# A change to a kernel

A Trainium2 kernel in raw Bass. Each change is traced through the code before it is run; then its result is given, and at the end why.

## The inputs

The reference program's inputs, by name, type and shape:

~~~text
x: float32 [32, 32, 512]
cond_128: float32 [32, 128]
fside_S_0: float32 [32]
L0_cond_weight: float32 [32, 8, 9]
L0_cond_c_weight: float32 [32, 128]
L0_ffn_w_gate: float32 [8, 170, 64]
L0_ffn_w_up: float32 [8, 170, 64]
L0_ffn_w_down: float32 [8, 64, 170]
L1_cond_W0: float32 [128, 128]
L1_cond_b0: float32 [128]
L1_cond_W1: float32 [128, 128]
L1_cond_b1: float32 [128]
L1_cond_W2: float32 [128, 8]
L1_cond_b2: float32 [8]
L1_cond_weight: float32 [8, 32, 32, 1]
L1_cond_bias_k: float32 [8, 32]
L1_ffn_gate_w: float32 [32, 512]
L1_ffn_expert_w: float32 [32, 512, 512]
L1_ffn_expert_b: float32 [32, 512]
~~~

## The kernel

This version passes the check below. Parts that the changes do not touch are left out, as marked.

~~~python
import concourse.bass as bass
from concourse import mybir
from contextlib import ExitStack
F32 = mybir.dt.float32
F32R = mybir.dt.float32r
BF16 = mybir.dt.bfloat16
I32 = mybir.dt.int32
U32 = mybir.dt.uint32
ALU = mybir.AluOpType
ACT = mybir.ActivationFunctionType
AX = mybir.AxisListType
P = 128
NB, CH, D = 32, 32, 512
TOK = NB * CH
NT = TOK // P
NPT = P // CH
R = D // P
TAPS = 9
QW = P + 2
OCT = 8
IN8, HID8, OUT8 = D // OCT, 170, D // OCT
OB = P // OCT
HC = -(-HID8 // OB)
HALF = TOK // 2
TPH = NT // 2
BW = HC * IN8
KC = 8
E = 32
DC = D // P
ONCE = 2
U = 10
NBUF = U + ONCE
EARLY = 3
LAG = 3
XU = 2
G0 = (E - ONCE) // U
CHUNKS = TOK // P
XMAX = 16
PADROW = 1 << 20
C_ID, C_IO, C_MK, C_TRI, C_THR, C_ONE = 0, 128, 160, 164, 196, 204
CF_W = C_ONE + P
B_UP, B_ONE = 0, P
CB_W = 2 * P
def build_adaln_ffn(nc, a):
    ctx = ExitStack()
    with ctx:
        def dram(name, shape, dt):
            return nc.dram_tensor(name, shape, dt, kind="Internal").ap()
# ... lines 49 to 52 left out
        def region(size):
            at = cur[0]
            cur[0] += -(-size // 32) * 32
            assert cur[0] <= nc.sbuf_usable_end, (cur[0], nc.sbuf_usable_end)
            return at
        def put(name, shape, dt, at):
            return nc.alloc_sbuf_tensor_at(name, shape, dt, offset=at)
        def own(name, shape, dt):
            n = 4 if dt != BF16 else 2
            for s in shape[1:]:
                n *= s
            return put(name, shape, dt, region(n))
        class Cursor:
            def __init__(self, at, size):
                self.at, self.end = at, at + size
            def put(self, name, shape, dt):
                n = 4 if dt != BF16 else 2
                for s in shape[1:]:
                    n *= s
                t = put(name, shape, dt, self.at)
                self.at += -(-n // 32) * 32
                assert self.at <= self.end, name
                return t
        MB = R * HC * P * 4
        YB = R * TOK * 4
# ... lines 78 to 94 left out
        yT = own("yT", [P, DC, P], F32)
# ... lines 96 to 116 left out
        wbuf = early[ONCE:] + early[:ONCE]
# ... lines 118 to 122 left out
        cbf = own("cbf", [P, CB_W], BF16)
        eb = own("eb", [E, D], F32)
        bd = own("bd", [P, NT, P], F32)
        gwt = own("gwt", [P, DC, E], F32)
        rec = own("rec", [P, NT, 2, 4], I32)
        rect = own("rect", [P, NBUF, 4], I32)
        amat = own("amat", [P, NT, E], BF16)
# ... lines 130 to 139 left out
        lg = own("lg", [P, E], F32)
        mx = own("mx", [P, 8], F32)
        ix = own("ix", [P, 8], U32)
        oh = own("oh", [P, 2, E], F32)
        gap = own("gap", [P, 1], F32)
        th = own("th", [P, 1], F32)
        comb = own("comb", [P, E], F32)
        junk = own("junk", [P, E], F32)
        sidf = own("sidf", [P, 2], F32)
        sid = own("sid", [P, NT, 2], I32)
        combT = own("combT", [E, P], F32)
        cnt = own("cnt", [E, 1], F32)
        more = own("more", [E, 1], F32)
        incl = own("incl", [E, 1], F32)
        before = own("before", [E, XMAX], F32)
        lst = own("lst", [1, 2 * XMAX + 1 + XMAX], F32)
        todo = own("todo", [1, 2 * XMAX + 1], I32)
        bank = [ctx.enter_context(nc.psum_tensor(f"bank{i}", [P, 512], F32)) for i in range(8)]
        CONV = bank[0:2]
        CBB = bank[2:4]
        PG, PU = bank[2:4], bank[5:7]
        PD = (bank[4], bank[7])
        G, UU, DN = bank[0:2], bank[2:4], bank[5:7]
        BY, BT = bank[4], bank[7]
        XT, RS = bank[0:2], bank[2:4]
        def sem(name):
            return ctx.enter_context(nc.semaphore(name))
        consts_in, conds_in, base_in, rest_in = (sem(s) for s in ("consts_in", "conds_in", "base_in", "rest_in"))
        xp_in = [sem(f"xp_in{g}") for g in range(NT)]
        acc_in = sem("acc_in")
        pads_in = sem("pads_in")
        w_in = [sem(f"w_in{b}") for b in range(NBUF)]
        dve_chain, act_chain = sem("dve_chain"), sem("act_chain")
        ctx_mm, diag_done, cb_mm, cb_done = (sem(s) for s in ("ctx_mm", "diag_done", "cb_mm", "cb_done"))
        h1_mm, h1_done, h2_mm, h2_done = (sem(s) for s in ("h1_mm", "h1_done", "h2_mm", "h2_done"))
        att_mm, att_max, att_exp, att_done = (sem(s) for s in ("att_mm", "att_max", "att_exp", "att_done"))
        attx_mm, attx_done, bd_done = (sem(s) for s in ("attx_mm", "attx_done", "bd_done"))
        asum_done, scale_mm, tern_done = (sem(s) for s in ("asum_done", "scale_mm", "tern_done"))
        pg_mm, pg_done, pu_mm, pu_done, pd_mm, pd_done = (sem(s) for s in ("pg_mm", "pg_done", "pu_mm", "pu_done", "pd_mm", "pd_done"))
        conv_mm, convt_done, y0hi_done, y0lo_done = (sem(s) for s in ("conv_mm", "convt_done", "y0hi_done", "y0lo_done"))
        g_mm, u_mm, silu_done, h_done, hhi_done, hlo_done = (sem(s) for s in ("g_mm", "u_mm", "silu_done", "h_done", "hhi_done", "hlo_done"))
        d_mm, acc_done = sem("d_mm"), sem("acc_done")
        y_mm, y_done, yt_mm, yt_done, lg_mm = (sem(s) for s in ("y_mm", "y_done", "yt_mm", "yt_done", "lg_mm"))
        y_stored = [sem(f"y_stored{i}") for i in range(2)]
        gap_done, th_done, choice_done, pos_mm, slots_done, combt_done, eb_mm, acc2_done = (
            sem(s) for s in ("gap_done", "th_done", "choice_done", "pos_mm", "slots_done", "combt_done", "eb_mm", "acc2_done"))
        recs_out = sem("recs_out")
        cnt_mm, more_done, incl_mm, before_done, list_mm, todo_done = (
            sem(s) for s in ("cnt_mm", "more_done", "incl_mm", "before_done", "list_mm", "todo_done"))
        rec_in = [sem(f"rec_in{b}") for b in range(NBUF)]
        yg_in = [sem(f"yg_in{b}") for b in range(NBUF)]
        res_out = sem("res_out")
        yg_zero, pool_steps = sem("yg_zero"), sem("pool_steps")
        xt_mm, xt_done, r_mm, res_done = (sem(s) for s in ("xt_mm", "xt_done", "r_mm", "res_done"))
        out_base = sem("out_base")
        ident = cf[:, C_ID:C_ID + P]
        iota = cf[:, C_IO:C_IO + E]
        bmask = cf[:, C_MK:C_MK + NPT]
        ones = cf[:, C_ONE:C_ONE + P]
        NCONST, NCOND, NREST = 5, 11, 5
        block = ctx.enter_context(nc.Block())
        def down_parts(g):
            return () if g < 2 else (g - 2,) if g < NT - 1 else range(NT - 3, OCT)
        def first_buffer(t):
            return U + t if t < ONCE else t - ONCE
        @block.sync
        def _(sp):
# ... lines 207 to 209 left out
            sp.dma_start(cf[:], a["cf"]).then_inc(consts_in, 16)
            sp.dma_start(xp[:, 0:NPT], a["xp"][:, 0:NPT]).then_inc(xp_in[0], 16)
            sp.dma_start(base[:], a["base"]).then_inc(base_in, 16)
            for g in range(1, NT):
                sp.dma_start(xp[:, NPT * g:NPT * (g + 1)], a["xp"][:, NPT * g:NPT * (g + 1)]).then_inc(xp_in[g], 16)
            sp.dma_start(acc[:], a["x"].rearrange("(j p) d -> p j d", p=P)).then_inc(acc_in, 16)
            sp.dma_start(slots.rearrange("(c p e) w -> p c (e w)", p=P, e=E),
                         a["pads"].unsqueeze(1).to_broadcast([P, CHUNKS + 1, 4 * E])).then_inc(pads_in, 16)
            def load_w(e, b):
                sp.dma_start(wbuf[b][:], a["w"][bass.ds(e, 1)].rearrange("a p c d -> p (a c) d")).then_inc(w_in[b], 16)
            def load_rec(chunk, e, b):
                sp.dma_start(rect[:, b], slots_v[bass.ds(chunk, 1), :, bass.ds(e, 1), :].rearrange("c p e w -> (c p) (e w)")).then_inc(rec_in[b], 16)
            for t in range(EARLY):
                load_w(t, first_buffer(t))
            def store_y(j):
                sp.wait_ge(y_done, j + 1)
                sp.dma_start(y_tab[P * j:P * (j + 1)], yv[:, j % 2]).then_inc(y_stored[j % 2], 16)
            def store_base(j):
                sp.wait_ge(acc2_done, j + 1)
                sp.dma_start(a["out"][P * j:P * (j + 1)], acc[:, j]).then_inc(out_base, 16)
            for j in range(NT):
                if j == TPH:
                    sp.wait_ge(u_mm, 2 * HC)
                    sp.wait_ge(g_mm, 2 * HC)
                    for t in range(EARLY, NBUF):
                        load_w(t, first_buffer(t))
                store_y(j)
                if j >= 1:
                    store_base(j - 1)
            store_base(NT - 1)
            sp.dma_start(a["out"][TOK:TOK + P], acc[:, 0]).then_inc(out_base, 16)
            sp.wait_ge(recs_out, 2 * NT * 16)
            for t in range(NBUF):
                load_rec(0, t, first_buffer(t))
            with sp.Fori(1, G0) as g:
                for u in range(U):
                    sp.wait_ge(r_mm, g * U + (ONCE + u - U + 1))
                    load_w(g * U + (ONCE + u), u)
                    sp.wait_ge(res_out, g * (16 * U) + 16 * (ONCE + u - U + 1))
# ... lines 249 to 258 left out
            with sp.If(bodies > 0):
                with sp.Fori(1, bodies + 1) as g:
                    for u in range(XU):
                        e = sp.value_load(todo[0:1, bass.ds(g * XU + u, 1)], min_val=0, max_val=E - 1)
                        c = sp.value_load(todo[0:1, bass.ds(g * XU + (u + XMAX), 1)], min_val=0, max_val=CHUNKS)
                        sp.wait_ge(r_mm, g * XU + (E + u - XU + 1))
                        load_w(e, u)
                        sp.wait_ge(res_out, g * (16 * XU) + 16 * (E + u - XU + 1))
                        load_rec(c, e, u)
            sp.wait_ge(res_out, bodies * (16 * XU) + 16 * (E + XU))
            sp.nop()
            sp.wait_ge(out_base, 16 * (NT + 1))
            sp.nop()
        @block.gpsimd
        def _(pool):
            for g in range(NT):
                pool.wait_ge(y0hi_done, g + 1)
                nc.gpsimd.tensor_tensor(y0lo[:, :, P * g:P * (g + 1)], convt[:, g % 2], y0hi[:, :, P * g:P * (g + 1)].bitcast(F32), ALU.subtract).then_inc(y0lo_done, 1)
            pool.wait_ge(pads_in, 16)
            pool.wait_ge(rest_in, NREST * 16)
            for j in range(NT):
                pool.wait_ge(slots_done, j + 1)
                for k in range(2):
                    pool.indirect_dma_start(out=slots, out_offset=bass.IndirectOffsetOnAxis(ap=sid[:, j, k:k + 1], axis=0),
                                            in_=rec[:, j, k], in_offset=None).then_inc(recs_out, 16)
            pool.wait_ge(d_mm, NT)
            for b in range(NBUF):
                nc.gpsimd.memset(yg[b][:], 0.0).then_inc(yg_zero, 1)
            pool.wait_ge(yg_zero, NBUF)
            for i in range(2):
                pool.wait_ge(y_stored[i], NT // 2 * 16)
            last_token, last_row = pool.to_reg(TOK - 1), pool.to_reg(TOK + P - 1)
            def gather(n, b, used=None):
                pool.wait_ge(rec_in[b], n * 16)
                if used is not None:
                    pool.wait_ge(xt_mm, used)
                pool.sem_inc(pool_steps, 1)
                pool.indirect_dma_start(out=yg[b][:], out_offset=None, in_=y_tab,
                                        in_offset=bass.IndirectOffsetOnAxis(ap=rect[:, b, 0:1].bitcast(U32), axis=0),
                                        bounds_check=last_token, oob_is_err=False).then_inc(yg_in[b], 16)
            def scatter(t, b):
                pool.wait_ge(res_done, t + 1)
                if not (isinstance(t, int) and t == 0):
                    pool.wait_ge(res_out, t * 16)
                pool.sem_inc(pool_steps, 1)
                pool.indirect_dma_start(out=a["out"], out_offset=bass.IndirectOffsetOnAxis(ap=rect[:, b, 1:2].bitcast(U32), axis=0),
                                        in_=res[b][:], in_offset=None, compute_op=ALU.add,
                                        bounds_check=last_row).then_inc(res_out, 16)
            for t in range(NBUF):
                gather(1, first_buffer(t))
                if t == LAG:
                    pool.wait_ge(out_base, 16 * (NT + 1))
                if t >= LAG:
                    scatter(t - LAG, first_buffer(t - LAG))
            with pool.Fori(1, G0) as g:
                for u in range(U):
                    gather(g + 1, u, g * U + (ONCE + u - U + 1))
                    scatter(g * U + (ONCE + u - LAG), (u - LAG) % U)
            for u in range(XU):
                gather(G0 + 1, u, E + u - U + 1)
                scatter(E + u - LAG, (E + u - LAG - ONCE) % U)
            for t in range(E + XU - LAG, E + XU):
                scatter(t, (t - ONCE) % U)
            pool.wait_ge(todo_done, 1)
            bodies = pool.value_load(todo[0:1, 2 * XMAX:2 * XMAX + 1], min_val=0, max_val=XMAX // XU - 1)
            with pool.If(bodies > 0):
                with pool.Fori(1, bodies + 1) as g:
                    for u in range(XU):
                        gather(g + (G0 + 1), u, g * XU + (E + u - XU + 1))
                    for u in range(XU):
                        scatter(g * XU + (E + u), u)
        @block.scalar
        def _(act):
            chain = [0]
            def link(ins):
                chain[0] += 1
                ins.then_inc(act_chain, 1)
                act.wait_ge(act_chain, chain[0])
# ... lines 337 to 343 left out
            for hm, bcol, h, hd in ((h1_mm, 0, h1, h1_done), (h2_mm, 1, h2, h2_done)):
                act.wait_ge(hm, 1)
                nc.scalar.activation(h[:], BY[:, NB * bcol:NB * (bcol + 1)], ACT.Gelu, bias=b01[:, bcol:bcol + 1]).then_inc(hd, 1)
                if bcol == 0:
                    act.wait_ge(base_in, 16)
# ... lines 349 to 353 left out
                    for h_ in range(2):
                        nc.scalar.activation(cb[:].rearrange("p n c -> p (n c)")[:, 512 * h_:512 * (h_ + 1)], CBB[h_][:], ACT.Copy).then_inc(cb_done, 1)
            act.wait_ge(att_max, 1)
            nc.scalar.activation(att[:], BY[0:NB, 64:64 + KC], ACT.Exp, bias=sm[:, 1:2], accum_out=sm[:, 2:3]).then_inc(att_exp, 1)
            def conv_hi(g):
                act.wait_ge(convt_done, g + 1)
                nc.scalar.activation(y0hi[:, :, P * g:P * (g + 1)], convt[:, g % 2], ACT.Copy).then_inc(y0hi_done, 1)
            def gate_table(k):
                act.wait_ge(pg_mm, k + 1)
                for h_ in range(2):
                    v = nc.scalar.activation(mg[:, 2 * h_:2 * h_ + 2, :, OB * k:OB * (k + 1)],
                                             PG[h_][:, 0:BW // 2].rearrange("p (r c o) -> p r c o", r=2, o=OB), ACT.Copy)
                v.then_inc(pg_done, 1)
            def down_table(k):
                act.wait_ge(pd_mm, k + 1)
                for h_, (c0, c1) in enumerate(((0, 6), (6, HC))):
                    v = nc.scalar.activation(md[:, c0:c1, OUT8 * k:OUT8 * (k + 1)],
                                             PD[h_][:, 0:(c1 - c0) * OUT8].rearrange("p (c o) -> p c o", o=OUT8), ACT.Copy)
                v.then_inc(pd_done, 1)
# ... lines 373 to 380 left out
            def silu(n):
                act.wait_ge(g_mm, n + 1)
                if n >= 2:
                    act.wait_ge(h_done, n - 1)
                nc.scalar.activation(stmp[:, n % 2], G[n % 2][:], ACT.Silu, scale=wsc[:, 0:1]).then_inc(silu_done, 1)
            def hid_hi(n):
                act.wait_ge(h_done, n + 1)
                nc.scalar.activation(hhi[:, n % HC], htmp[:, n % 2], ACT.Copy).then_inc(hhi_done, 1)
            def y_evac(j):
                act.wait_ge(y_mm, j + 1)
                if j == 0:
                    act.wait_ge(y0lo_done, NT)
                if j >= 2:
                    act.wait_ge(y_stored[j % 2], j // 2 * 16)
                    act.wait_ge(yt_mm, j - 1)
                nc.scalar.activation(yv[:, j % 2], BY[:], ACT.Identity, bias=aggb[:, j:j + 1]).then_inc(y_done, 1)
            def yt_evac(j):
                act.wait_ge(yt_mm, j + 1)
                if j >= 1:
                    act.wait_ge(lg_mm, j)
                nc.scalar.activation(yT[:].rearrange("p c t -> p (c t)"), BT[:], ACT.Copy).then_inc(yt_done, 1)
            def weight_tanh(j):
                act.wait_ge(gap_done, j + 1)
                nc.scalar.activation(th[:], gap[:], ACT.Tanh, scale=0.5).then_inc(th_done, 1)
            act.wait_ge(tern_done, 3)
            for half in range(2):
                for c in range(HC):
                    n = half * HC + c
                    silu(n)
                    if c >= 1:
                        hid_hi(n - 1)
                    if half == 1:
                        j = TPH - 1
                        if c == 0:
                            y_evac(j)
                        if c == 1:
                            yt_evac(j)
                        if c == 3:
                            weight_tanh(j)
                hid_hi(half * HC + HC - 1)
                for t in range(1, TPH + half):
                    j = half * TPH + t - 1
                    y_evac(j)
                    yt_evac(j)
                    weight_tanh(j)
            def evac(t, n, b, scattered=None):
                act.wait_ge(rec_in[b], n * 16)
                act.wait_ge(r_mm, t + 1)
                if scattered is not None:
                    act.wait_ge(res_out, scattered)
                nc.scalar.activation(res[b][:], RS[b % 2][:], ACT.Copy, scale=rect[:, b, 2:3].bitcast(F32)).then_inc(res_done, 1)
            for t in range(NBUF):
                evac(t, 1, first_buffer(t))
            with act.Fori(1, G0) as g:
# ... lines 435 to 445 left out
        def _(dve):
            chain = [0]
            def link(ins):
                chain[0] += 1
                ins.then_inc(dve_chain, 1)
                dve.wait_ge(dve_chain, chain[0])
            dve.wait_ge(consts_in, NCONST * 16)
            dve.wait_ge(ctx_mm, 1)
            nc.vector.tensor_tensor(diag[:], BT[0:NB, 0:CH].unsqueeze(1).to_broadcast([NB, NB, CH]),
                                    ident[0:NB, 0:NB].unsqueeze(2).to_broadcast([NB, NB, CH]), ALU.mult).then_inc(diag_done, 1)
            dve.wait_ge(scale_mm, 1)
            nc.vector.tensor_scalar(wsc[:], BT[:, 32:35], 1.0 / (OCT * HID8 * IN8), None, ALU.mult).then_inc(dve_chain, 1)
            chain[0] += 1
            dve.wait_ge(dve_chain, chain[0])
            nc.vector.tensor_scalar(thr[:], wsc[:], 0.5, None, ALU.mult).then_inc(dve_chain, 1)
            nc.vector.tensor_scalar(nthr[:], wsc[:], -0.5, None, ALU.mult).then_inc(dve_chain, 1)
            nc.vector.tensor_tensor(sud[:], wsc[:, 1:2], wsc[:, 2:3], ALU.mult).then_inc(dve_chain, 1)
            chain[0] += 3
            dve.wait_ge(dve_chain, chain[0])
            def quantize(m):
                link(nc.vector.tensor_scalar(low[:], base[:, m], nthr[:, m:m + 1], None, ALU.is_lt))
                nc.vector.scalar_tensor_tensor(tern[:, m], base[:, m], thr[:, m:m + 1], low[:], ALU.is_gt, ALU.subtract).then_inc(tern_done, 1)
                dve.wait_ge(tern_done, m + 1)
            def conv_evac(g):
                dve.wait_ge(conv_mm, g + 1)
                if g == 0:
                    dve.wait_ge(cb_done, 2)
                if g >= 2:
                    dve.wait_ge(y0hi_done, g - 1)
                    dve.wait_ge(y0lo_done, g - 1)
                nc.vector.tensor_tensor(convt[:, g % 2].rearrange("p r (n c) -> p r n c", c=CH),
                                        CONV[g % 2][:].rearrange("p (n r c) -> p r n c", n=NPT, c=CH),
                                        cb[:, NPT * g:NPT * (g + 1)].unsqueeze(1).to_broadcast([P, R, NPT, CH]), ALU.add).then_inc(convt_done, 1)
            def up_table(k):
                dve.wait_ge(pu_mm, k + 1)
                for h_ in range(2):
                    v = nc.vector.tensor_copy(mu[:, 2 * h_:2 * h_ + 2, :, OB * k:OB * (k + 1)],
                                              PU[h_][:, 0:BW // 2].rearrange("p (r c o) -> p r c o", r=2, o=OB))
                v.then_inc(pu_done, 1)
            quantize(0)
            quantize(1)
            for g in range(NT):
                conv_evac(g)
                up_table(g)
                if g == 0:
                    quantize(2)
                    dve.wait_ge(att_mm, 1)
                    link(nc.vector.reduce_max(sm[:, 0:1], BY[0:NB, 64:64 + KC], axis=AX.X))
                    nc.vector.tensor_scalar(sm[:, 1:2], sm[:, 0:1], -1.0, None, ALU.mult).then_inc(att_max, 1)
                    dve.wait_ge(att_exp, 1)
                    link(nc.vector.reciprocal(sm[:, 3:4], sm[:, 2:3]))
                    nc.vector.tensor_scalar(att[:], att[:], sm[:, 3:4], None, ALU.mult).then_inc(att_done, 1)
                if g == 1:
                    dve.wait_ge(attx_done, 1)
                    link(nc.vector.tensor_tensor(prod[:, 0:NT, :], attx[:], bkr[:].unsqueeze(1).to_broadcast([P, NT, KC]), ALU.mult))
                    link(nc.vector.tensor_reduce(aggb[:], prod[:, 0:NT, :], AX.X, ALU.add))
                if g >= 1:
                    for t in ((g - 1, NT - 1) if g == NT - 1 else (g - 1,)):
                        link(nc.vector.tensor_tensor(prod[:], wrep[:], attx[:, t].unsqueeze(1).to_broadcast([P, CH, KC]), ALU.mult))
                        link(nc.vector.tensor_reduce(aggt[:], prod[:], AX.X, ALU.add))
                        link(nc.vector.tensor_tensor(bd[:, t].rearrange("p (b o) -> p b o", b=NPT),
                                                     aggt[:].unsqueeze(1).to_broadcast([P, NPT, CH]),
                                                     bmask.unsqueeze(2).to_broadcast([P, NPT, CH]), ALU.mult))
            def hidden(n):
                dve.wait_ge(silu_done, n + 1)
                dve.wait_ge(u_mm, n + 1)
                if n >= 2:
                    dve.wait_ge(hhi_done, n - 1)
                    dve.wait_ge(hlo_done, n - 1)
                nc.vector.tensor_tensor(htmp[:, n % 2], UU[n % 2][:], stmp[:, n % 2], ALU.mult).then_inc(h_done, 1)
            def hid_lo(n):
                dve.wait_ge(hhi_done, n + 1)
                nc.vector.tensor_tensor(hlo[:, n % HC], htmp[:, n % 2], hhi[:, n % HC].bitcast(F32), ALU.subtract).then_inc(hlo_done, 1)
            def acc_evac(j):
                if j == 0:
                    dve.wait_ge(acc_in, 16)
                dve.wait_ge(d_mm, j + 1)
                nc.vector.scalar_tensor_tensor(acc[:, j], DN[j % 2][:], sud[:, 0:1], acc[:, j], ALU.mult, ALU.add).then_inc(acc_done, 1)
            def choose(j):
                dve.wait_ge(lg_mm, j + 1)
                link(nc.vector.max(mx[:], BY[:, 0:E]))
                nc.vector.tensor_tensor(gap[:], mx[:, 0:1], mx[:, 1:2], ALU.subtract).then_inc(gap_done, 1)
                link(nc.vector.max_index(ix[:], mx[:], BY[:, 0:E]))
                for k in range(2):
                    link(nc.vector.tensor_scalar(oh[:, k], iota, ix[:, k:k + 1], None, ALU.is_equal))
                link(nc.vector.tensor_tensor(amat[:, j], oh[:, 0], oh[:, 1], ALU.add))
            def weigh(j):
                dve.wait_ge(th_done, j + 1)
                for k, s in ((0, 0.5), (1, -0.5)):
                    link(nc.vector.tensor_scalar(rec[:, j, k, 2:3].bitcast(F32), th[:], s, 0.5, ALU.mult, ALU.add))
                link(nc.vector.tensor_scalar(comb[:], oh[:, 0], rec[:, j, 0, 2:3].bitcast(F32), None, ALU.mult))
                nc.vector.scalar_tensor_tensor(comb[:], oh[:, 1], rec[:, j, 1, 2:3].bitcast(F32), comb[:], ALU.mult, ALU.add).then_inc(choice_done, 1)
            def place(j):
                dve.wait_ge(pos_mm, j + 1)
                nc.vector.tensor_copy(combT[:], BY[0:E, 64:64 + P]).then_inc(combt_done, 1)
                link(nc.vector.scalar_tensor_tensor(lg[:], BY[:, E:2 * E], float(E), iota, ALU.mult, ALU.add))
                for k in range(2):
                    link(nc.vector.scalar_tensor_tensor(junk[:], iota, ix[:, k:k + 1], lg[:], ALU.is_equal, ALU.mult, accum_out=sidf[:, k:k + 1]))
                nc.vector.tensor_copy(sid[:, j], sidf[:]).then_inc(slots_done, 1)
                dve.wait_ge(slots_done, j + 1)
            def add_bias(j):
                dve.wait_ge(eb_mm, j + 1)
                nc.vector.tensor_tensor(acc[:, j], acc[:, j], BT[:], ALU.add).then_inc(acc2_done, 1)
            dve.wait_ge(rest_in, NREST * 16)
            for half in range(2):
                for c in range(HC):
                    n = half * HC + c
                    hidden(n)
                    if c >= 1:
                        hid_lo(n - 1)
                    if half == 1:
                        j = TPH - 1
                        if c == 2:
                            choose(j)
                        if c == 3:
                            weigh(j)
                        if c == 4:
                            place(j)
                        if c == 5:
                            add_bias(j)
                hid_lo(half * HC + HC - 1)
                acc_evac(half * TPH)
                for t in range(1, TPH + half):
                    j = half * TPH + t - 1
                    choose(j)
                    weigh(j)
                    place(j)
                    add_bias(j)
                    if t < TPH:
                        acc_evac(j + 1)
            def xt_evac(i, u, first=False):
                dve.wait_ge(xt_mm, i + 1)
                if not first:
                    dve.wait_ge(r_mm, i - 1)
                nc.vector.tensor_copy(xT[u % 2][:].rearrange("p c t -> p (c t)"), XT[u % 2][:]).then_inc(xt_done, 1)
            xt_evac(0, 0, True)
            xt_evac(1, 1, True)
            dve.wait_ge(cnt_mm, 1)
            link(nc.vector.tensor_copy(cnt[:], BY[0:E, 0:1]))
            nc.vector.tensor_scalar(junk[0:E, 0:8], cf[0:E, C_THR:C_THR + 8], cnt[:, 0:1], 0.0, ALU.is_lt, ALU.add, accum_out=more[:]).then_inc(more_done, 1)
            dve.wait_ge(incl_mm, 1)
            link(nc.vector.tensor_copy(incl[:], BY[0:E, 0:1]))
            nc.vector.tensor_scalar(before[:], iota[0:E, 0:XMAX], incl[:, 0:1], None, ALU.is_ge).then_inc(before_done, 1)
            dve.wait_ge(list_mm, 1)
            ends = lst[:, 2 * XMAX + 1:]
            link(nc.vector.tensor_copy(lst[:, 0:2 * XMAX + 1], BY[0:1, 0:2 * XMAX + 1]))
            link(nc.vector.tensor_scalar(ends, lst[:, 0:XMAX], float(E), None, ALU.is_ge))
            link(nc.vector.tensor_tensor(lst[:, 0:XMAX], lst[:, 0:XMAX], ends, ALU.subtract))
            link(nc.vector.scalar_tensor_tensor(lst[:, XMAX:2 * XMAX], iota[0:1, 0:XMAX], 1.0, lst[:, XMAX:2 * XMAX], ALU.add, ALU.subtract))
            link(nc.vector.scalar_tensor_tensor(junk[0:1, 0:XMAX], ends, float(CHUNKS), lst[:, XMAX:2 * XMAX], ALU.mult, ALU.max))
            link(nc.vector.tensor_copy(lst[:, XMAX:2 * XMAX], junk[0:1, 0:XMAX]))
            link(nc.vector.tensor_scalar(junk[0:1, 0:XMAX // XU - 1], cf[0:1, C_IO + XU:C_IO + XMAX:XU], lst[:, 2 * XMAX:2 * XMAX + 1], 0.0, ALU.is_lt, ALU.add,
                                         accum_out=lg[0:1, 0:1]))
            nc.vector.tensor_copy(todo[:, 2 * XMAX:2 * XMAX + 1], lg[0:1, 0:1]).then_inc(dve_chain, 1)
            chain[0] += 1
            link(nc.vector.tensor_copy(todo[:, 0:2 * XMAX], lst[:, 0:2 * XMAX]))
# ... lines 602 to 615 left out
        def _(pe):
# ... lines 617 to 619 left out
            mm(BT[0:NB, 0:CH], cond[:], cwt[:], start=True, stop=False)
            mm(BT[0:NB, 0:CH], ones[0:1, 0:NB], rows[:, 0:CH], start=False, stop=True).then_inc(ctx_mm, 1)
            mm(BY[:, 0:NB], w0s[:], cond[:], start=True, stop=True).then_inc(h1_mm, 1)
            pe.wait_ge(diag_done, 1)
            for h_ in range(2):
                v = mm(CBB[h_][:], ones[0:NB, :], diag[:].rearrange("b n c -> b (n c)")[:, 512 * h_:512 * (h_ + 1)], start=True, stop=True)
            v.then_inc(cb_mm, 1)
            def conv(g):
                pe.wait_ge(xp_in[g], 16)
                if g >= 2:
                    pe.wait_ge(convt_done, g - 1)
                for b in range(NPT):
                    for s in range(3):
                        v = mm(CONV[g % 2][:, P * b:P * (b + 1)], xp[:, NPT * g + b, s:s + P], wc[:, s], start=(s == 0), stop=(s == 2))
                v.then_inc(conv_mm, 1)
            def table(k, m, banks, made, used):
                if k >= 1:
                    pe.wait_ge(used, k)
                cut = BW // 2 if m < 2 else 6 * OUT8
                for h_, (c0, c1) in enumerate(((0, cut), (cut, BW))):
                    v = mm(banks[h_][:, 0:c1 - c0], perm[:, k], tern[:, m, c0:c1], start=True, stop=True)
                v.then_inc(made, 1)
            pe.wait_ge(asum_done, 3)
            mm(BT[:, 32:35], ones, asum[:], start=True, stop=True).then_inc(scale_mm, 1)
            pe.wait_ge(h1_done, 1)
            mm(BY[:, NB:2 * NB], w1s[:], h1[:], start=True, stop=True).then_inc(h2_mm, 1)
            conv(0)
            pe.wait_ge(h2_done, 1)
            mm(BY[0:NB, 64:64 + KC], h2[:], w2s[:], start=True, stop=False)
            mm(BY[0:NB, 64:64 + KC], ones[0:1, 0:NB], rows[:, CH:CH + KC], start=False, stop=True).then_inc(att_mm, 1)
            pe.wait_ge(cb_done, 2)
            for g in range(NT):
# ... lines 652 to 657 left out
                if g == 1:
                    pe.wait_ge(att_done, 1)
                    for t in range(NT):
                        v = mm(BT[:, 64 + KC * t:64 + KC * (t + 1)], sel[:, t], att[:], start=True, stop=True)
                    v.then_inc(attx_mm, 1)
                if g == 2:
# ... lines 664 to 668 left out
            pe.wait_ge(pu_done, OCT)
            def hidden(n, half):
                c = n % HC
                if n % HC == 0:
                    pe.wait_ge(y0hi_done, (half + 1) * TPH)
                    pe.wait_ge(y0lo_done, (half + 1) * TPH)
                for banks, tab, used, made in ((G, mg, silu_done, g_mm), (UU, mu, h_done, u_mm)):
                    if n >= 2:
                        pe.wait_ge(used, n - 1)
                    for r in range(R):
                        for part, y in enumerate((y0hi, y0lo)):
                            v = mm(banks[n % 2][:], tab[:, r, c], y[:, r, HALF * half:HALF * (half + 1)],
                                   start=(r == 0 and part == 0), stop=(r == R - 1 and part == 1))
                    v.then_inc(made, 1)
            def layer2_y(j):
                pe.wait_ge(acc_done, j + 1)
                if j >= 1:
                    pe.wait_ge(slots_done, j)
                mm(BY[:], bd[:, j], acc[:, j], start=True, stop=True).then_inc(y_mm, 1)
            def layer2_yt(j):
                pe.wait_ge(y_done, j + 1)
                if j >= 1:
                    pe.wait_ge(acc2_done, j)
                for c in range(DC):
                    v = nc.tensor.transpose(BT[:, P * c:P * (c + 1)], yv[:, j % 2, P * c:P * (c + 1)], ident)
                v.then_inc(yt_mm, 1)
            def layer2_logits(j):
                pe.wait_ge(yt_done, j + 1)
                for c in range(DC):
                    v = mm(BY[:, 0:E], yT[:, c], gwt[:, c], start=(c == 0), stop=(c == DC - 1))
                v.then_inc(lg_mm, 1)
            def layer2_positions(j):
                pe.wait_ge(choice_done, j + 1)
                for t in range(j):
                    mm(BY[:, E:2 * E], cbf[:, B_ONE:B_ONE + P], amat[:, t], start=(t == 0), stop=False)
                mm(BY[:, E:2 * E], cbf[:, B_UP:B_UP + P], amat[:, j], start=(j == 0), stop=True)
                nc.tensor.transpose(BY[0:E, 64:64 + P], comb[:], ident).then_inc(pos_mm, 1)
            def layer2_bias(j):
                pe.wait_ge(combt_done, j + 1)
                mm(BT[:], combT[:], eb[:], start=True, stop=True).then_inc(eb_mm, 1)
            layer2 = (layer2_y, layer2_yt, layer2_logits, layer2_positions, layer2_bias)
            def down(j, steps):
                half, t = divmod(j, TPH)
                if j >= 2:
                    pe.wait_ge(acc_done, j - 1)
                for c in range(HC):
                    if t == 0:
                        pe.wait_ge(hhi_done, half * HC + c + 1)
                        pe.wait_ge(hlo_done, half * HC + c + 1)
                    for part, h in enumerate((hhi, hlo)):
                        v = mm(DN[j % 2][:], h[:, c, P * t:P * (t + 1)], md[:, c], start=(c == 0 and part == 0), stop=(c == HC - 1 and part == 1))
                    if steps and c % 2 == 1:
                        layer2[c // 2](j - 1)
                v.then_inc(d_mm, 1)
            for half in range(2):
                for c in range(HC):
                    hidden(half * HC + c, half)
                    if half == 1 and c < len(layer2):
                        layer2[c](TPH - 1)
                pe.wait_ge(pd_done, OCT)
                for t in range(TPH):
                    down(half * TPH + t, t >= 1)
            for step in layer2:
                step(NT - 1)
            def transposes(t, n, b, first=False):
                pe.wait_ge(yg_in[b], n * 16)
                if not first:
                    pe.wait_ge(xt_done, t - 1)
                for c in range(DC):
                    v = nc.tensor.transpose(XT[b % 2][:, P * c:P * (c + 1)], yg[b][:, P * c:P * (c + 1)], ident)
                v.then_inc(xt_mm, 1)
            def product(t, n, b, first=False):
                pe.wait_ge(xt_done, t + 1)
                pe.wait_ge(w_in[b], n * 16)
                if not first:
                    pe.wait_ge(res_done, t - 1)
                for c in range(DC):
                    v = mm(RS[b % 2][:], xT[b % 2][:, c], wbuf[b][:, c], start=(c == 0), stop=(c == DC - 1))
                v.then_inc(r_mm, 1)
            transposes(0, 1, first_buffer(0), True)
            for j in range(NT):
                v = mm(BY[0:E, 0:1], amat[:, j], cbf[:, B_ONE:B_ONE + 1], start=(j == 0), stop=(j == NT - 1))
            v.then_inc(cnt_mm, 1)
            transposes(1, 1, first_buffer(1), True)
            product(0, 1, first_buffer(0), True)
            pe.wait_ge(more_done, 1)
            mm(BY[0:E, 0:1], cf[0:E, C_TRI:C_TRI + E], more[:], start=True, stop=True).then_inc(incl_mm, 1)
            pe.wait_ge(before_done, 1)
            mm(BY[0:1, 0:XMAX], ones[0:E, 0:1], before[:], start=True, stop=True)
            mm(BY[0:1, XMAX:2 * XMAX], more[:], before[:], start=True, stop=True)
            mm(BY[0:1, 2 * XMAX:2 * XMAX + 1], more[:], ones[0:E, 0:1], start=True, stop=True).then_inc(list_mm, 1)
            for t in range(2, NBUF):
                transposes(t, 1, first_buffer(t))
# ... lines 762 to 781 left out
def layouts(i):
# ... lines 783 to 802 left out
    def hidden_pad(w, axis):
        shape = list(w.shape)
        shape[axis] = HC * OB
        p = np.zeros(shape, f)
        p[tuple(slice(0, n) for n in w.shape)] = w
        return p
# ... lines 809 to 820 left out
    out["wrep"] = np.tile(i["L1_cond_weight"][..., 0].transpose(2, 1, 0), (NPT, 1, 1))
    out["bkr"] = np.tile(i["L1_cond_bias_k"].T, (NPT, 1))
# ... lines 823 to 825 left out
    def bf16_bits(v):
        return (np.ascontiguousarray(v).view(np.uint32) >> 16).astype(np.uint16)
# ... lines 828 to 831 left out
    S = np.zeros((OCT, OCT, OCT), f)
    S[0, 0, 0] = 1
    for n in range(1, OCT):
        S[0, n, n] = S[n, 0, n] = 1
        S[n, n, 0] = -1
# ... lines 837 to 868 left out
def kernel(**inputs):
    import numpy as np
    import concourse.bacc as bacc
    from concourse.bass_utils import run_bass_kernel_spmd
    arrays = layouts({k: np.asarray(v) for k, v in inputs.items()})
    nc = bacc.Bacc("TRN2", target_bir_lowering=False, num_devices=1)
    a = {k: nc.dram_tensor(f"in_{k}", v.shape, mybir.dt.from_np(v.dtype), kind="ExternalInput").ap() for k, v in arrays.items()}
    a["out"] = nc.dram_tensor("out", (TOK + P, D), F32, kind="ExternalOutput").ap()
    build_adaln_ffn(nc, a)
    r = run_bass_kernel_spmd(nc, [{f"in_{k}": v for k, v in arrays.items()}], core_ids=[0])
    return r.results[0]["out"][0:TOK].reshape(NB, CH, D)
~~~

## The check

Each version is built for the chip and then run in the instruction-level simulator with its race detector on. The run must end, and the outputs must be finite and agree with the reference within bounds. A version can fail by a data race, a semaphore race, a deadlock, NaN or inf, wrong values, a read of memory that it has not written, or a refusal by the build. The simulator fills memory that was never written with NaN and refuses most reads of bytes that still belong to an earlier tile.

## Change 1, to the kernel above

~~~diff
--- before.py
+++ after.py
@@ -31,7 +31,7 @@
 U = 10
 NBUF = U + ONCE
 EARLY = 3
-LAG = 3
+LAG = 5
 XU = 2
 G0 = (E - ONCE) // U
 CHUNKS = TOK // P
@@ -162,6 +162,10 @@
         G, UU, DN = bank[0:2], bank[2:4], bank[5:7]
         BY, BT = bank[4], bank[7]
         XT, RS = bank[0:2], bank[2:4]
+        def LG(j):
+            return DN[0] if j == TPH - 1 else G[0]
+        def PS(j):
+            return DN[0] if j in (TPH - 2, TPH - 1) else UU[0]
         def sem(name):
             return ctx.enter_context(nc.semaphore(name))
         consts_in, conds_in, base_in, rest_in = (sem(s) for s in ("consts_in", "conds_in", "base_in", "rest_in"))
@@ -189,7 +193,7 @@
         rec_in = [sem(f"rec_in{b}") for b in range(NBUF)]
         yg_in = [sem(f"yg_in{b}") for b in range(NBUF)]
         res_out = sem("res_out")
-        yg_zero, pool_steps = sem("yg_zero"), sem("pool_steps")
+        yg_zero, pool_steps, sp_steps = sem("yg_zero"), sem("pool_steps"), sem("sp_steps")
         xt_mm, xt_done, r_mm, res_done = (sem(s) for s in ("xt_mm", "xt_done", "r_mm", "res_done"))
         out_base = sem("out_base")
         ident = cf[:, C_ID:C_ID + P]
@@ -216,7 +220,9 @@
             sp.dma_start(slots.rearrange("(c p e) w -> p c (e w)", p=P, e=E),
                          a["pads"].unsqueeze(1).to_broadcast([P, CHUNKS + 1, 4 * E])).then_inc(pads_in, 16)
             def load_w(e, b):
-                sp.dma_start(wbuf[b][:], a["w"][bass.ds(e, 1)].rearrange("a p c d -> p (a c) d")).then_inc(w_in[b], 16)
+                for h_ in range(2):
+                    sp.dma_start(wbuf[b][:, 2 * h_:2 * h_ + 2],
+                                 a["w"][bass.ds(e, 1), :, 2 * h_:2 * h_ + 2].rearrange("a p c d -> p (a c) d")).then_inc(w_in[b], 16)
             def load_rec(chunk, e, b):
                 sp.dma_start(rect[:, b], slots_v[bass.ds(chunk, 1), :, bass.ds(e, 1), :].rearrange("c p e w -> (c p) (e w)")).then_inc(rec_in[b], 16)
             for t in range(EARLY):
@@ -227,16 +233,18 @@
             def store_base(j):
                 sp.wait_ge(acc2_done, j + 1)
                 sp.dma_start(a["out"][P * j:P * (j + 1)], acc[:, j]).then_inc(out_base, 16)
-            for j in range(NT):
-                if j == TPH:
+            for half in range(2):
+                for t in range(TPH):
+                    store_y(half * TPH + t)
+                    if t >= 2:
+                        store_base(half * TPH + t - 2)
+                for t in range(TPH - 2, TPH):
+                    store_base(half * TPH + t)
+                if half == 0:
                     sp.wait_ge(u_mm, 2 * HC)
                     sp.wait_ge(g_mm, 2 * HC)
                     for t in range(EARLY, NBUF):
                         load_w(t, first_buffer(t))
-                store_y(j)
-                if j >= 1:
-                    store_base(j - 1)
-            store_base(NT - 1)
             sp.dma_start(a["out"][TOK:TOK + P], acc[:, 0]).then_inc(out_base, 16)
             sp.wait_ge(recs_out, 2 * NT * 16)
             for t in range(NBUF):
@@ -266,9 +274,8 @@
                         sp.wait_ge(res_out, g * (16 * XU) + 16 * (E + u - XU + 1))
                         load_rec(c, e, u)
             sp.wait_ge(res_out, bodies * (16 * XU) + 16 * (E + XU))
-            sp.nop()
+            sp.sem_inc(sp_steps, 1)
             sp.wait_ge(out_base, 16 * (NT + 1))
-            sp.nop()
         @block.gpsimd
         def _(pool):
             for g in range(NT):
@@ -410,19 +417,25 @@
                     if c >= 1:
                         hid_hi(n - 1)
                     if half == 1:
-                        j = TPH - 1
                         if c == 0:
-                            y_evac(j)
-                        if c == 1:
-                            yt_evac(j)
+                            y_evac(TPH - 1)
                         if c == 3:
-                            weight_tanh(j)
+                            yt_evac(TPH - 1)
+                        if c == 6:
+                            weight_tanh(TPH - 1)
                 hid_hi(half * HC + HC - 1)
-                for t in range(1, TPH + half):
-                    j = half * TPH + t - 1
-                    y_evac(j)
-                    yt_evac(j)
-                    weight_tanh(j)
+                for t in range(1, TPH):
+                    j = half * TPH + t
+                    y_evac(j - 1)
+                    if t >= 2:
+                        weight_tanh(j - 2)
+                    yt_evac(j - 1)
+                if half == 0:
+                    weight_tanh(TPH - 2)
+            y_evac(NT - 1)
+            weight_tanh(NT - 2)
+            yt_evac(NT - 1)
+            weight_tanh(NT - 1)
             def evac(t, n, b, scattered=None):
                 act.wait_ge(rec_in[b], n * 16)
                 act.wait_ge(r_mm, t + 1)
@@ -523,9 +536,9 @@
                 nc.vector.scalar_tensor_tensor(acc[:, j], DN[j % 2][:], sud[:, 0:1], acc[:, j], ALU.mult, ALU.add).then_inc(acc_done, 1)
             def choose(j):
                 dve.wait_ge(lg_mm, j + 1)
-                link(nc.vector.max(mx[:], BY[:, 0:E]))
+                link(nc.vector.max(mx[:], LG(j)[:, 0:E]))
                 nc.vector.tensor_tensor(gap[:], mx[:, 0:1], mx[:, 1:2], ALU.subtract).then_inc(gap_done, 1)
-                link(nc.vector.max_index(ix[:], mx[:], BY[:, 0:E]))
+                link(nc.vector.max_index(ix[:], mx[:], LG(j)[:, 0:E]))
                 for k in range(2):
                     link(nc.vector.tensor_scalar(oh[:, k], iota, ix[:, k:k + 1], None, ALU.is_equal))
                 link(nc.vector.tensor_tensor(amat[:, j], oh[:, 0], oh[:, 1], ALU.add))
@@ -537,8 +550,8 @@
                 nc.vector.scalar_tensor_tensor(comb[:], oh[:, 1], rec[:, j, 1, 2:3].bitcast(F32), comb[:], ALU.mult, ALU.add).then_inc(choice_done, 1)
             def place(j):
                 dve.wait_ge(pos_mm, j + 1)
-                nc.vector.tensor_copy(combT[:], BY[0:E, 64:64 + P]).then_inc(combt_done, 1)
-                link(nc.vector.scalar_tensor_tensor(lg[:], BY[:, E:2 * E], float(E), iota, ALU.mult, ALU.add))
+                nc.vector.tensor_copy(combT[:], PS(j)[0:E, 64:64 + P]).then_inc(combt_done, 1)
+                link(nc.vector.scalar_tensor_tensor(lg[:], PS(j)[:, E:2 * E], float(E), iota, ALU.mult, ALU.add))
                 for k in range(2):
                     link(nc.vector.scalar_tensor_tensor(junk[:], iota, ix[:, k:k + 1], lg[:], ALU.is_equal, ALU.mult, accum_out=sidf[:, k:k + 1]))
                 nc.vector.tensor_copy(sid[:, j], sidf[:]).then_inc(slots_done, 1)
@@ -554,25 +567,38 @@
                     if c >= 1:
                         hid_lo(n - 1)
                     if half == 1:
-                        j = TPH - 1
                         if c == 2:
-                            choose(j)
+                            place(TPH - 2)
                         if c == 3:
-                            weigh(j)
-                        if c == 4:
-                            place(j)
+                            add_bias(TPH - 2)
                         if c == 5:
-                            add_bias(j)
+                            choose(TPH - 1)
+                        if c == 6:
+                            weigh(TPH - 1)
+                        if c == 8:
+                            place(TPH - 1)
+                        if c == 10:
+                            add_bias(TPH - 1)
                 hid_lo(half * HC + HC - 1)
-                acc_evac(half * TPH)
-                for t in range(1, TPH + half):
-                    j = half * TPH + t - 1
-                    choose(j)
-                    weigh(j)
-                    place(j)
-                    add_bias(j)
-                    if t < TPH:
-                        acc_evac(j + 1)
+                for t in range(TPH):
+                    j = half * TPH + t
+                    if t >= 2:
+                        choose(j - 2)
+                        weigh(j - 2)
+                        place(j - 2)
+                        add_bias(j - 2)
+                    acc_evac(j)
+                if half == 0:
+                    choose(TPH - 2)
+                    weigh(TPH - 2)
+            choose(NT - 2)
+            weigh(NT - 2)
+            place(NT - 2)
+            choose(NT - 1)
+            weigh(NT - 1)
+            add_bias(NT - 2)
+            place(NT - 1)
+            add_bias(NT - 1)
             def xt_evac(i, u, first=False):
                 dve.wait_ge(xt_mm, i + 1)
                 if not first:
@@ -680,56 +706,88 @@
                             v = mm(banks[n % 2][:], tab[:, r, c], y[:, r, HALF * half:HALF * (half + 1)],
                                    start=(r == 0 and part == 0), stop=(r == R - 1 and part == 1))
                     v.then_inc(made, 1)
-            def layer2_y(j):
+            issued = {"yt": 0, "bias": 0}
+            def y(j):
                 pe.wait_ge(acc_done, j + 1)
                 if j >= 1:
-                    pe.wait_ge(slots_done, j)
+                    pe.wait_ge(y_done, j)
                 mm(BY[:], bd[:, j], acc[:, j], start=True, stop=True).then_inc(y_mm, 1)
-            def layer2_yt(j):
+            def bank_read():
+                if issued["yt"]:
+                    pe.wait_ge(yt_done, issued["yt"])
+                if issued["bias"]:
+                    pe.wait_ge(acc2_done, issued["bias"])
+            def yt(j):
                 pe.wait_ge(y_done, j + 1)
-                if j >= 1:
-                    pe.wait_ge(acc2_done, j)
+                bank_read()
                 for c in range(DC):
                     v = nc.tensor.transpose(BT[:, P * c:P * (c + 1)], yv[:, j % 2, P * c:P * (c + 1)], ident)
                 v.then_inc(yt_mm, 1)
-            def layer2_logits(j):
+                issued["yt"] += 1
+            def logits(j):
                 pe.wait_ge(yt_done, j + 1)
+                if j >= 1:
+                    pe.wait_ge(choice_done, j)
+                if j == TPH - 1:
+                    pe.wait_ge(slots_done, j)
                 for c in range(DC):
-                    v = mm(BY[:, 0:E], yT[:, c], gwt[:, c], start=(c == 0), stop=(c == DC - 1))
+                    v = mm(LG(j)[:, 0:E], yT[:, c], gwt[:, c], start=(c == 0), stop=(c == DC - 1))
                 v.then_inc(lg_mm, 1)
-            def layer2_positions(j):
+            def positions(j):
                 pe.wait_ge(choice_done, j + 1)
+                if j >= 1:
+                    pe.wait_ge(slots_done, j)
                 for t in range(j):
-                    mm(BY[:, E:2 * E], cbf[:, B_ONE:B_ONE + P], amat[:, t], start=(t == 0), stop=False)
-                mm(BY[:, E:2 * E], cbf[:, B_UP:B_UP + P], amat[:, j], start=(j == 0), stop=True)
-                nc.tensor.transpose(BY[0:E, 64:64 + P], comb[:], ident).then_inc(pos_mm, 1)
-            def layer2_bias(j):
+                    mm(PS(j)[:, E:2 * E], cbf[:, B_ONE:B_ONE + P], amat[:, t], start=(t == 0), stop=False)
+                mm(PS(j)[:, E:2 * E], cbf[:, B_UP:B_UP + P], amat[:, j], start=(j == 0), stop=True)
+                nc.tensor.transpose(PS(j)[0:E, 64:64 + P], comb[:], ident).then_inc(pos_mm, 1)
+            def bias(j):
                 pe.wait_ge(combt_done, j + 1)
+                bank_read()
                 mm(BT[:], combT[:], eb[:], start=True, stop=True).then_inc(eb_mm, 1)
-            layer2 = (layer2_y, layer2_yt, layer2_logits, layer2_positions, layer2_bias)
-            def down(j, steps):
+                issued["bias"] += 1
+            L = TPH - 1
+            beside_hidden = {0: (y, L), 1: (positions, L - 1), 2: (yt, L), 3: (bias, L - 1), 4: (logits, L), 7: (positions, L), 9: (bias, L)}
+            def beside_down(j):
+                t = j % TPH
+                return {**({1: (y, j - 1), 4: (yt, j - 1), 8: (logits, j - 1)} if t >= 1 else {}),
+                        **({6: (positions, j - 2), 10: (bias, j - 2)} if t >= 2 else {})}
+            def down(j):
                 half, t = divmod(j, TPH)
                 if j >= 2:
                     pe.wait_ge(acc_done, j - 1)
+                if j == TPH:
+                    pe.wait_ge(slots_done, TPH)
+                steps = beside_down(j)
                 for c in range(HC):
                     if t == 0:
                         pe.wait_ge(hhi_done, half * HC + c + 1)
                         pe.wait_ge(hlo_done, half * HC + c + 1)
                     for part, h in enumerate((hhi, hlo)):
                         v = mm(DN[j % 2][:], h[:, c, P * t:P * (t + 1)], md[:, c], start=(c == 0 and part == 0), stop=(c == HC - 1 and part == 1))
-                    if steps and c % 2 == 1:
-                        layer2[c // 2](j - 1)
-                v.then_inc(d_mm, 1)
+                    if c == HC - 1:
+                        v.then_inc(d_mm, 1)
+                    if c in steps:
+                        step, tile = steps[c]
+                        step(tile)
             for half in range(2):
                 for c in range(HC):
+                    if half == 1 and c == 1:
+                        pe.wait_ge(choice_done, TPH - 1)
                     hidden(half * HC + c, half)
-                    if half == 1 and c < len(layer2):
-                        layer2[c](TPH - 1)
+                    if half == 1 and c in beside_hidden:
+                        step, tile = beside_hidden[c]
+                        step(tile)
                 pe.wait_ge(pd_done, OCT)
                 for t in range(TPH):
-                    down(half * TPH + t, t >= 1)
-            for step in layer2:
-                step(NT - 1)
+                    down(half * TPH + t)
+            y(NT - 1)
+            positions(NT - 2)
+            yt(NT - 1)
+            logits(NT - 1)
+            bias(NT - 2)
+            positions(NT - 1)
+            bias(NT - 1)
             def transposes(t, n, b, first=False):
                 pe.wait_ge(yg_in[b], n * 16)
                 if not first:
@@ -739,7 +797,7 @@
                 v.then_inc(xt_mm, 1)
             def product(t, n, b, first=False):
                 pe.wait_ge(xt_done, t + 1)
-                pe.wait_ge(w_in[b], n * 16)
+                pe.wait_ge(w_in[b], n * 32)
                 if not first:
                     pe.wait_ge(res_done, t - 1)
                 for c in range(DC):
~~~

### Trace

1. Hunks in order.
 - `LAG` goes 3→5, which changes Pool gather/scatter interleaving on `yg`, `res`, `rect`.
 - `LG(j)` and `PS(j)` are new: logits in bank0 (bank5 for tile 3), positions in bank2 (bank5 for tiles 2 and 3).
 - `sp_steps` is a new semaphore.
 - `load_w` becomes two DMAs, 32 counts per load.
 - SP store order is rewritten, and the final nops go.
 - ACT and DVE layer-2 schedules are rewritten.
 - `choose` and `place` read `LG`/`PS`.
 - PE steps `y`, `yt`, `logits`, `positions`, `bias` get new waits and places, and `d_mm` is incremented before the c=10 step.
 - `product` waits `n * 32`.
 Constants: NT=8, TPH=4, HC=11, L=3, NBUF=12, U=10, G0=3.

2. LAG. The prologue scatters 0..6. The loop at g=1,u=0 gives `scatter(7, (0-5)%10=5)`; tile 7 was gathered into `first_buffer(7)=5`. The loop ends at g=2,u=9 with 26. Then come 27 and 28 in buffers 5 and 6, then `range(29, 34)` in buffers 7,8,9,0,1; tiles 32 and 33 sit in 0 and 1. Could the longer lag starve a buffer? Gather 12+u needs rec load 12+u, which needs `res_out` for scatter 2+u; scatters to 6+u are already issued. Gather 32 needs scatter 22 at most, with 26 issued. No cycle. Scatter 0 still follows the `out_base` wait, now at t=5. The ACT loop's `scattered` arguments are left out; evac reuses a buffer ten tiles back, well behind a lag of 5.

3. `load_w`. Halves write `wbuf[b][:, 0:2]` and `[:, 2:4]`, together the four chunks; the `(a c)` group has a of size 1, as before. Two DMAs share `w_in[b]`. The Trainium skill's DMA page warns that a partial count proves nothing when DMAs share a semaphore. Here every printed wait is `n * 32`, the full total, and the next load into b is issued only after `r_mm` shows the previous product done. A wait cannot be met by another load's increments.

4. SP order. Half 0 is y0, y1, y2, base0, y3, base1, base2, base3, then `u_mm`/`g_mm` 22, loads, y4, y5, y6, base4, and so on. Does ACT wait for a store stuck behind base3? `y_evac(4)` needs `y_stored[0]` at 32, from y0 and y2; `y_evac(5)` needs 32 from y1 and y3. Both precede base3. `y_evac(6)` needs y4, behind base3, which needs `add_bias(3)` at DVE c=10 of half 1; that needs no ACT step later than c=10. Weight loads come later than before, never earlier. The `sp_steps` increment is waited on by nobody.

5. Half 0 on PE. down(1): y(0), yt(0), logits(0) into bank0. Last reader of bank0 is silu(10); down(0) waited `hhi_done` 11, which follows `h_done` 11 and `silu_done` 11. Bank2's reader hidden(10) is covered by the same chain. `y(0)` writes bank4, released by `pd_done` 8.
 down(2): y(1), yt(1), positions(0), logits(1), bias(0). DVE runs acc_evac(0), acc_evac(1), choose(0), weigh(0), place(0), add_bias(0), acc_evac(2). weigh(0) needs tanh(0), which ACT issues after y_evac(1); y(1) needs only `acc_done` 2 and `y_done` 1. positions(0) at c=6 then meets `choice_done` 1. add_bias(0) needs bias(0) at c=10, whose `bank_read` waits `yt_done` 2; met by yt_evac(1), whose `lg_mm` 1 is past. acc_evac(2) follows, and down(3)'s y(2) waits `acc_done` 3. No cycle.
 down(3) repeats with tiles 2 and 1. DVE ends with choose(2), weigh(2); ACT's extra `weight_tanh(TPH - 2)` supplies `th_done` 3.

6. Half 1 beside hidden. hidden(11) uses banks 1 and 3. Before hidden(12) overwrites banks 0 and 2, `pe.wait_ge(choice_done, TPH - 1)` orders choose(2)'s reads of bank0; weigh(2) also follows place(1)'s `slots_done` wait, covering bank2. positions(2) at c=1 writes bank5: its reader acc_evac(2) is ordered by `acc_done` 3 in y(2). place(2) at DVE c=2 reads it. yt(3) at c=2 waits `yt_done` 3, `acc2_done` 2.
 bias(2) at c=3 waits `yt_done` 4. ACT gives that at c=3 after silu(14) and hid_hi(13); these need `g_mm` 15 (hidden(14), issued before the bias) and `h_done` 14 (DVE c=2). DVE's place(2) needs positions(2), already issued. This meets.
 logits(3) at c=4 writes bank5 after `slots_done` 3; the combT copy of the same bank was seen through `combt_done` 3 in bias(2). choose(3) c=5, tanh c=6, weigh c=6, positions(3) PE c=7 after `choice_done` 4, place c=8, bias(3) PE c=9 after `acc2_done` 3, add_bias c=10. Each consumer stands at a later c than its producer, or later in the same c.

7. down(4) writes bank5: is place(3) finished? `pe.wait_ge(slots_done, TPH)` gives 4. It covers choose(3) too. down(5..7) match half 0; bank0 and bank2 were released by `hhi_done` 22.

8. Tail. PE: y7, pos6, yt7, logits7, bias6, pos7, bias7. ACT: y7, tanh6, yt7, tanh7. DVE: choose6, weigh6, place6, choose7, weigh7, add6, place7, add7.
 pos6 needs weigh6, which needs tanh6 after y_evac(7), after y(7): met. y(7) needs acc_evac(7), behind add_bias(5), whose bias(5) is at down(7) c=10; acc_evac(7) needs `d_mm` 8, incremented before that step. logits7 needs yt_evac(7): met. choose7 is ahead of add6, and bias6 comes after logits7 on PE: met. pos7 waits `choice_done` 8, `slots_done` 7. bias7 waits `acc2_done` 7.

9. Single-copy tiles. `ix` and `oh`: choose(j+1) always comes after place(j), including 2→3 and 6→7. `gap`: choose(7) follows weigh(6), which waited tanh6. `comb`: weigh(7) follows place(6)'s `pos_mm` 7. `combT`: place(7) follows add_bias(6), which waited `eb_mm` 7, so the matmul had read it. `yT`: yt_evac waits `lg_mm` j. `yv`: `yt_mm` j-1 and the store wait are kept.

10. Removed wait: `y` used `slots_done`, now `y_done` j. BY has no other layer-2 user, so that is enough. BT is shared by yt and bias. The `issued` counters equal the real reads due: before yt(4), `yt_done` 4 and `acc2_done` 4.

11. Handover to experts. transposes(0) writes bank0 (`first_buffer(0)=10`), which choose(7) read; `choice_done` 8 was waited in positions(7). product(0) writes bank2, which place(7) read; it waits `xt_done` 1, issued after DVE's `slots_done` 8 wait. cnt's matmul in BY follows `y_done` 8.

12. Accumulation bits. logits(3) and positions(2)/(3) share bank5, and a start clears the whole bank's bits on the quadrants it writes. The groups are issued one after another, none left open, and down's groups are closed there; steps inside down use other banks. The local `y` in `hidden` shadows only inside that function.

13. Weighing: no fault found. The riskiest new access is the bank5 sharing among down, logits(3) and positions(2)/(3), closed by `slots_done, j` in logits, `choice_done, j + 1` in positions and `slots_done, TPH` in down(4). Remaining risk lies in the left-out aliasing and loop lines. The forecast is a pass.

Verdict before the run: it passes the check (chance of passing: 88 in 100).

### Result

The version passed the check.

## Why change 1 passed

A near version failed with a data race:

~~~text
PsumBankConflict: PSUM bank conflict (core 0): DVE READ(bank0) and the earlier PE WRITE(bank0) both use PSUM bank 0, partitions 0-31, and nothing orders them: the earlier instruction is PE instruction #419 and engine DVE is only synchronized with PE instructions through #411.
Prior Instruction I-2801 :  PE Matmult out=[dt.float32@bank0_set:[[512, 128], [1, 32]]] in=[dt.float32@gwt_125_set+96:[[128, 128], [1, 32]], dt.float32@yT_60_set+384:[[512, 128], [1, 128]]] start_tensor_calc=False stop_tensor_calc=True tile_size=(128, 128) tile_position=(0, 0)  update:S[lg_mm]++1
[cut]
~~~

From that version to this one:

~~~diff
--- before.py
+++ after.py
@@ -166,5 +166,5 @@
             return DN[0] if j == TPH - 1 else G[0]
         def PS(j):
-            return DN[0] if j in (TPH - 2, TPH - 1) else G[0]
+            return DN[0] if j in (TPH - 2, TPH - 1) else UU[0]
         def sem(name):
             return ctx.enter_context(nc.semaphore(name))
@@ -729,4 +729,6 @@
                 if j >= 1:
                     pe.wait_ge(choice_done, j)
+                if j == TPH - 1:
+                    pe.wait_ge(slots_done, j)
                 for c in range(DC):
                     v = mm(LG(j)[:, 0:E], yT[:, c], gwt[:, c], start=(c == 0), stop=(c == DC - 1))
~~~

Logits and positions now share PE, DVE and a few banks out of step. `logits(j)` can be issued while `place(j - 1)` still reads the positions bank, because `pe.wait_ge(choice_done, j)` covers `choose` and `weigh` of tile j-1 but not `place`.

For ordinary tiles the banks differ: `LG` gives `G[0]` (bank 0) and `PS` gives `UU[0]` (bank 2). The next `positions` reuses bank 2 only after `slots_done, j`. `logits(3)` does land in bank 5, where `place(2)` reads, and `if j == TPH - 1: pe.wait_ge(slots_done, j)` orders it. The `combt_done` wait in `bias(2)` covers only the `combT` copy, not the following read into `lg`.

The near version had `G[0]` in `PS`. Its message names a PE matmul with `lg_mm` on bank 0 and a DVE read ordered only through PE #411. Likely that is `place(0)` against `logits(1)`: after `positions(0)` at c=6 come four `down` matmuls and four logits matmuls, and 411 + 8 = 419. The near version lacks the bank 5 wait too, but its message reports only bank 0, so that case is not shown by itself.

The rule comes from the message. The Trainium skill's PSUM page agrees: two engines in one bank and quadrant must be ordered, reads against writes included, even at disjoint columns.

On a chip. No chip run of this version is shown, and a pass in the simulator leaves that open.

The trace in hindsight. The forecast was right. 

Step 6 decided most: it placed `logits(3)` in bank 5 "after `slots_done` 3" and credited `combt_done` 3 with the `combT` copy alone. Step 1 recorded banks 0 and 2 for the other tiles, but no step set `place(j - 1)` against `logits(j)` there. So the separation that the near version lacked was recorded, not argued.

The pass settles, for the simulator, the doubt in step 13 about unseen aliasing and loop lines, and the wait cycles tested in steps 4 to 8. Step 2 rested partly on left-out lines, the ACT loop's `scattered` arguments.

To carry over. When a reschedule lets one tile's matmul be issued before the previous tile's reads finish, check each PSUM bank the two share for a wait that covers the last DVE read, not just an earlier one, whatever columns they use.
